# A change to a kernel

A Trainium2 kernel in Tile for eight cores. Each change is traced through the code before it is run; then its result is given, and at the end why.

## The inputs

From the reference program:

~~~python
kernel_name = 'mk_early_fusion_d1_tok_img1024_r4_d589b7'
~~~

The reference program's inputs, by name, type and shape, before any split over the cores:

~~~text
x: bfloat16 [32, 96, 96, 3]
txt: bfloat16 [32, 128, 256]
L0_tok_W: bfloat16 [256, 768]
L0_tok_b: bfloat16 [256]
L0_attn_W_Q: bfloat16 [256, 256]
L0_attn_W_K: bfloat16 [256, 256]
L0_attn_W_V: bfloat16 [256, 256]
L0_ffn_g_info: bfloat16 [12, 2, 256]
L0_ffn_W_qkv: bfloat16 [256, 768]
L0_ffn_W_proj: bfloat16 [256, 256]
L0_ffn_b_proj: bfloat16 [256]
~~~

## The kernel

This version passes the check below. Parts that the changes do not touch are left out, as marked.

~~~python
import numpy as np
import ml_dtypes
from contextlib import ExitStack
from concourse import mybir, bass
from concourse.libnrt import PhysicalAddress, get_dma_mask_from_physical, logical_to_physical_core_id
BF = mybir.dt.bfloat16
F32 = mybir.dt.float32
AF = mybir.ActivationFunctionType
ALU = mybir.AluOpType
AX = mybir.AxisListType
ET_ = mybir.EngineType
S = 164
SA = slice(100, 228)
def acol(bi):
    return slice(100, 164) if bi == 0 else slice(0, 64)
def bcol(bi):
    return slice(0, 100) if bi == 0 else slice(64, 164)
def babs(bi):
    return slice(0, 100) if bi == 0 else slice(228, 328)
def sabs(bi):
    return slice(164 * bi, 164 * bi + 164)
NA = 64
NB = 100
REG = 5
LIMIT = 120.0
def input_shard_spec():
    c8 = ("core_a", "core_b", "hbm")
    return {"x": (c8, None, None, None), "txt": (c8, None, None)}
def _consts():
    bf = ml_dtypes.bfloat16
    ident = np.eye(128, dtype=np.float32)
    maskA = np.full((128, 128), -1e30, np.float32)
    for bi in range(2):
# ... lines 34 to 54 left out
    for bi in range(2):
# ... lines 56 to 66 left out
def _rep():
    r = np.zeros((128, 4, 128), np.float32)
    for j in range(4):
        for g in range(4):
            for c in range(2):
                r[32 * j + 16 * c + g, g, 32 * j + 16 * c : 32 * j + 16 * c + 16] = 1
    return r.astype(ml_dtypes.bfloat16)
def kernel(tc, ins, outs):
    nc = tc.nc
    out = outs[0]
    V, A, G, T, SP = nc.vector, nc.scalar, nc.gpsimd, nc.tensor, nc.sync
# ... lines 78 to 80 left out
    with tc.sbuf_pool(name="sb", bufs=1) as pool, tc.sbuf_pool(name="wk", bufs=3) as wk, tc.psum_pool(name="ps", bufs=1) as pp:
        def sb(shape, dt, name):
            return pool.tile(shape, dt, name=name)
        def psm(shape, dt=F32):
            return pp.tile(shape, dt, name="jk", tag="jk", bufs=1)
# ... lines 86 to 91 left out
        txB = sb([NB, 4, 256], BF, "txB")
# ... lines 93 to 103 left out
        mv = [sb([128, 6, 2], F32, f"mv{l}") for l in range(2)]
# ... lines 105 to 110 left out
        G.affine_select(out=ident_t[:], in_=ident_t[:], pattern=[[-1, 128]], compare_op=ALU.is_equal, fill=0.0, base=0, channel_multiplier=1)
        for m, q in ((4, G), (0, A), (1, SP), (5, G), (2, A), (3, SP)):
            q.dma_start(out=xi[m // 3][24 * (m % 3) : 24 * (m % 3) + 24], in_=xv[m])
        A.dma_start(out=txB[:], in_=txt[:, 28:128, :].rearrange("b t d -> t b d"))
        for bi in range(2):
            [A, SP][bi].dma_start(out=txA[64 * bi : 64 * bi + 36], in_=ins["L0_tok_b"].rearrange("(o z k) -> o z k", o=1, z=1).broadcast_to([36, 2, 256]))
            [A, SP][bi].dma_start(out=txA[64 * bi + 36 : 64 * bi + 64], in_=txt.rearrange("(p i) t d -> i t p d", i=2)[bi, 0:28])
        G.dma_start(out=wq[:], in_=ins["L0_attn_W_Q"].rearrange("(c p) k -> p c k", p=128))
        G.dma_start(out=wk_[:], in_=ins["L0_attn_W_K"].rearrange("(c p) k -> p c k", p=128))
# ... lines 120 to 128 left out
        G.dma_start(out=gb[:], in_=ins["L0_ffn_g_info"][0, 0:1, :].broadcast_to([128, 256]))
        SP.dma_start(out=wqkv[:], in_=ins["L0_ffn_W_qkv"].rearrange("(c p) k -> p c k", p=128))
        G.dma_start(out=bp[:], in_=ins["L0_ffn_b_proj"].rearrange("(o k) -> o k", o=1).broadcast_to([128, 256]))
# ... lines 132 to 136 left out
        ident = ident_t[:]
# ... lines 138 to 152 left out
        h2B = sb([NB, 4, 256], F32, "h2B")
        lnT = sb([128, 2, 2, 2 * S], BF, "lnT")
        ln2T = sb([128, 2, 2, 356], BF, "ln2T")
        rstd = [sb([128, 6], F32, f"rstd{l}") for l in range(2)]
        def mi(l, t):
            return t if l == 0 else (3 * t if t < 2 else 3 * ((t - 2) // 2) + 1 + t % 2)
        MAN = {ET_.PE, ET_.DVE, ET_.Activation, ET_.Pool}
        def cl(t):
            return ((t, SA) if t < 2 else ((t - 2) // 2, babs(t % 2)))
        def rows(t):
            return 128 if t < 2 else NB
        GT = sb([128, 2, 2, 2 * S], BF, "GT")
# ... lines 165 to 171 left out
        WT = sb([128, 6, 256], BF, "WT")
        WQT = sb([128, 2, 256], BF, "WQT")
        WKT = sb([128, 2, 256], BF, "WKT")
        M = sb([128, 2, 256], BF, "M")
# ... lines 176 to 191 left out
        EA = [sb([128, 16, S], BF, f"EA{p}") for p in range(2)]
        EB = [sb([NB, 16, S], BF, f"EB{b}") for b in range(4)]
# ... lines 194 to 205 left out
        def dgl(z):
            return bass.AP(tensor=z.tensor, offset=z.offset, ap=[list(z.ap[0]), list(z.ap[1]), [33, 4], [16, 2]])
# ... lines 208 to 211 left out
        def h2b(t):
            return h2bA[:, t] if t < 2 else h2bB[:, t - 2]
        def bsum(t):
            return (None, t, 128) if t < 2 else (t % 2, (t - 2) // 2, NB)
# ... lines 216 to 221 left out
        H = S // 2
        def robust():
            rw = lambda shape, dt, name: wk.tile(shape, dt, name=name, bufs=1)
# ... lines 225 to 297 left out
        CY = 0.515e-3
        HOP = {"P": 0.21, "V": 0.15, "A": 0.15, "G": 0.15, "X": 0.1}
        XC = {"P": 0.55, "V": 0.8, "A": 0.55, "G": 0.85}
        NBUF = {"pm": 3, "pst": 2}
        class Ps:
            def __init__(s, tag, shape, dt=F32):
                s.tag, s.shape, s.dt, s.t = tag, shape, dt, None
            def __getitem__(s, k):
                return s.t[k]
        def op(e, fn, r=(), w=(), d=None, bonus=0.0, wt=0.9):
            if isinstance(e, str):
                e = {e: d}
            ops.append(dict(e=e, fn=fn, r=list(r), w=list(w), bonus=bonus, wt=wt, i=len(ops)))
        def vd(n, half=False):
            return 0.065 + n * (0.00052 if half else 0.00104)
        def ad(n):
            return 0.055 + n * 0.000833
        def pd(*cols):
            return sum(max(0.027, c * CY) for c in cols)
        def schedule(arrive, t0):
# ... lines 318 to 342 left out
            for o in ops:
                for x in o["deps"]:
                    succ[x].append(o["i"])
            for o in reversed(ops):
# ... lines 347 to 349 left out
            free = {"P": t0, "V": 10.4, "A": t0, "G": 13.7}
            fin, eng, order = {}, {}, []
            todo = set(range(len(ops)))
            slots = {k: [] for k in NBUF}
            while todo:
                cand = []
                for i in todo:
                    o = ops[i]
                    if any(x not in fin for x in o["deps"]):
                        continue
                    base = o["arr"]
                    if o["alloc"] is not None and o["alloc"].tag in NBUF:
                        tg = o["alloc"].tag
                        if len(slots[tg]) >= NBUF[tg]:
                            old = slots[tg][-NBUF[tg]]
                            if any(x not in fin for x in old.ops):
                                continue
                            base = max([base] + [fin[x] + HOP[eng[x][0]] for x in old.ops])
                    for e, d in o["e"].items():
                        st = base
                        for x in o["deps"]:
                            same = eng[x] == e
                            h = (0.0 if e == "P" else 0.1) if same else HOP[eng[x][0]]
                            st = max(st, fin[x] + h)
                        st = st if e == "X" else max(st, free[e])
# ... lines 375 to 379 left out
                s0 = min(c[0] for c in cand)
                best = None
                for c in cand:
                    if c[0] <= s0 + WIN:
                        key = (c[2], c[1])
                        if best is None or key < best[0]:
                            best = (key, c)
                st, en, _, i, e = best[1]
                alt = [c for c in cand if c[3] == i]
                st, en, _, i, e = min(alt, key=lambda c: c[1])
                todo.discard(i)
                fin[i], eng[i] = en, e
                if e == "X":
                    for k in free:
                        free[k] = max(free[k] + 0.45, en)
                else:
                    free[e] = en
                if ops[i]["alloc"] is not None and ops[i]["alloc"].tag in NBUF:
                    slots[ops[i]["alloc"].tag].append(ops[i]["alloc"])
                order.append((st, en, i, e))
            return order
        def replay(arrive, t0, seq):
            schedule(arrive, t0)
            free = {"P": t0, "V": 10.4, "A": t0, "G": 13.7}
            fin, eng, order = {}, {}, []
            for o in ops:
                for k in o["r"]:
# ... lines 407 to 409 left out
            for tok in seq.split():
                i, e = int(tok[:-1]), tok[-1]
                o = ops[i]
                st = o["arr"]
                if o["alloc"] is not None and o["alloc"].tag in NBUF:
                    sl = slots[o["alloc"].tag]
                    if len(sl) >= NBUF[o["alloc"].tag]:
                        st = max([st] + [fin[x] + HOP[eng[x]] for x in sl[-NBUF[o["alloc"].tag]].ops])
                    sl.append(o["alloc"])
                for x in o["deps"]:
                    st = max(st, fin[x] + ((0.0 if e == "P" else 0.1) if eng[x] == e else HOP[eng[x]]))
                d = o["e"][e]
                for k in o["r"]:
                    if isinstance(k, Ps):
                        for x in k.rd:
                            if eng[x] != e:
                                st = max(st, fin[x] + HOP[eng[x]])
                        k.rd.append(i)
                if e == "X":
                    for k in free:
                        free[k] = max(free[k], st) + XC[k]
                else:
# ... lines 432 to 434 left out
                    free[e] = st + d
                fin[i], eng[i] = st + d, e
                order.append((st, st + d, i, e))
            return order
        KROB, BS, WIN, CAP = 14, 10, 0.12, 1.0
        JUNK, NEED, DUMP = True, 9000, True
        ORDER = ""
        ARR = dict(tokW=11.9, xi0=12.92, xi1=13.13, wq=13.53, txB=14.15, wk_=14.66, txA=15.14, gb=15.05, bp=15.34, c1=15.9, wv=16.3, cf=16.73, wqkv=17.92, wps=19.1, rep=20.7)
        F_ = {}
        def big(name, shape, dt):
            F_[name] = sb(shape, dt, name)
            return F_[name]
        def wcopy(eng, o, i_):
            if eng == "A":
                A.activation(o, i_, AF.Copy)
            else:
                V.tensor_copy(out=o, in_=i_)
        def either(n, half=False):
            return {"V": vd(n, half), "A": ad(n)}
        for half in range(2):
            pt = Ps("pm", [128, 3, 2, 128], BF)
            def f(pt=pt, half=half):
                for kk in range(3):
                    for o in range(2):
                        k = half * 3 + kk
                        T.transpose(pt[:, kk, o], tokW[:, o, k * 128 : (k + 1) * 128], ident)
            op("P", lambda e, f=f: f(), ["tokW"], [pt], pd(*[128] * 6), 20)
            op({"V": 0.47, "A": 0.69}, lambda e, pt=pt, half=half: wcopy(e, WT[:, half * 3 : half * 3 + 3], pt[:].rearrange("p k o c -> p k (o c)")), [pt], [f"WT{half}"], bonus=20)
        for i in range(2):
            pt = Ps("pm", [128, 6, 72], BF)
            def f(pt=pt, i=i):
                xf = xi[i][:].rearrange("p a b -> p (a b)")
                for k in range(6):
                    T.transpose(pt[:, k], xf[:, k * 128 : (k + 1) * 128], ident[0:72, 0:72])
            op("P", lambda e, f=f: f(), [f"xi{i}"], [pt], pd(*[72] * 6), 20)
            for m_ in range(3):
                def g(e, pt=pt, i=i, m_=m_):
                    m = 3 * i + m_
                    o = xT[:].rearrange("p k (b u) -> p k b u", b=4)[:, :, :, m : m + 31 : 6]
                    wcopy(e, o, pt[:, :, 24 * m_ : 24 * m_ + 24].rearrange("p k (b n) -> p k b n", b=4))
                op("VA"[i], g, [pt], [f"xT{i}{m_}"], (0.215, 0.175)[i], 20)
        phs = []
        xks = [f"xT{i}{m}" for i in range(2) for m in range(3)]
        for p in range(2):
            ph = Ps("pst", [128, 2, 512])
            def f(e, ph=ph, p=p):
                o = ph[:, 0, 0:256]
                for k in range(6):
                    T.matmul(o, xT[:, k, 128 * p : 128 * p + 128], WT[:, k], start=k == 0, stop=False)
            op("P", f, xks + ["WT0", "WT1"], [ph, f"ph{p}"], pd(*[256] * 6), 12 - 6 * p)
            op("P", lambda e, ph=ph, p=p: T.matmul(ph[:, 0, 0:256], ident, txA[:, p], start=False, stop=True), ["txA", f"ph{p}"], [ph], pd(256), 12 - 6 * p)
            phs.append(ph)
        for w, dst, nm in ((wq, WQT, "wq"), (wk_, WKT, "wk_")):
            pt = Ps("pm", [128, 2, 2, 128], BF)
            def f(e, pt=pt, w=w):
                for d in range(2):
                    for i in range(2):
                        T.transpose(pt[:, d, i], w[:, i, d * 128 : (d + 1) * 128], ident)
            op("P", f, [nm], [pt], pd(*[128] * 4), 5)
            op(either(512, True), lambda e, pt=pt, dst=dst: wcopy(e, dst[:], pt[:].rearrange("p k o c -> p k (o c)")), [pt], [nm + "T"], bonus=5)
        pm = Ps("pm", [128, 2, 256])
        def f(e, pm=pm):
            for i in range(2):
                for d in range(2):
                    T.matmul(pm[:, i], WQT[:, d, i * 128 : (i + 1) * 128], WKT[:, d], start=d == 0, stop=d == 1)
        op("P", f, ["wqT", "wk_T"], [pm], pd(*[256] * 4), 5)
        def f(e, pm=pm):
            if e == "A":
                A.activation(M[:], pm[:], AF.Copy, scale=1.0 / 16.0)
            else:
                V.tensor_scalar(M[:], pm[:], 1.0 / 16.0, None, op0=ALU.mult)
        op(either(512), f, [pm], ["M"], bonus=5)
        def stats(l, t, src, n, key, bonus):
            st = big(f"st{l}{t}", [128, 6], F32)
            op("V", lambda e: V.bn_stats(out=st[:n], in_=src()), [key], [f"st{l}{t}"], 0.335, bonus)
            op("V", lambda e: V.bn_aggr(out=mv[l][:n, mi(l, t)], in_=st[:n]), [f"st{l}{t}"], [f"mv{l}{t}"], 0.075, bonus)
        def rstd_(l, ts, bonus):
            c = sorted(mi(l, t) for t in ts)
            assert c == list(range(c[0], c[-1] + 1))
            c = slice(c[0], c[-1] + 1)
            op("A", lambda e: A.activation(rstd[l][:, c], mv[l][:, c, 1], AF.Ln, bias=eps[:]), [f"mv{l}{t}" for t in ts], [f"rl{l}{t}" for t in ts], 0.19, bonus)
            op("A", lambda e: A.activation(rstd[l][:, c], rstd[l][:, c], AF.Exp, scale=-0.5), [f"rl{l}{t}" for t in ts], [f"rstd{l}{t}" for t in ts], 0.10, bonus)
        xns = {}
        B0_ = (11, 7)
        def normed(l, t, src, n, key, bonus, psum=False, eng="V"):
            xn = big(f"xn{l}{t}", [128, 256], BF)
            i = mi(l, t)
            deps = [key, f"mv{l}{t}", f"rstd{l}{t}"]
            if eng == "A":
                nb = big(f"nb{l}{t}", [128, 1], F32)
                op("V", lambda e: V.scalar_tensor_tensor(nb[:n], mv[l][:n, i, 0:1], -1.0, rstd[l][:n, i : i + 1], op0=ALU.mult, op1=ALU.mult), deps[1:], [f"nb{l}{t}"], 0.07, bonus)
                op("A", lambda e: A.activation(xn[:n], src(), AF.Identity, scale=rstd[l][:n, i : i + 1], bias=nb[:n]), deps + [f"nb{l}{t}"], [f"xn{l}{t}"], 0.49, bonus)
            else:
                dv = 0.45 if psum else 0.26 if l == 0 else 0.33
                op({"V": dv} if psum else {"V": dv, "G": 1.19}, lambda e: (G if e == "G" else V).tensor_scalar(xn[:n], src(), mv[l][:n, i, 0:1], rstd[l][:n, i : i + 1], op0=ALU.subtract, op1=ALU.mult), deps, [f"xn{l}{t}"], bonus=bonus)
            xns[l, t] = xn
        def flips(l, p, dst, bonus):
            ptB = Ps("pm", [128, 2, 2, 128], BF)
            def f(e):
                for b in range(2):
                    for c in range(2):
                        T.transpose(ptB[:, b, c, :NB], xns[l, 2 + 2 * p + b][:NB, c * 128 : (c + 1) * 128], ident[:NB, :NB])
            op("P", f, [f"xn{l}{2 + 2 * p}", f"xn{l}{3 + 2 * p}"], [ptB], pd(*[100] * 4), bonus, 0.6)
            def g(e):
                o = dst[:, :, p].rearrange("p c s -> p c s")
                o = bass.AP(tensor=o.tensor, offset=o.offset, ap=[list(o.ap[0]), list(o.ap[1]), [228, 2], [1, NB]])
                wcopy(e, o, ptB[:].rearrange("p b c s -> p c b s")[:, :, :, :NB])
            op(either(400, True), g, [ptB], [f"lnTB{l}{p}"], bonus=bonus)
            ptA = Ps("pm", [128, 2, 128], BF)
            def f(e):
                for c in range(2):
                    T.transpose(ptA[:, c], xns[l, p][:, c * 128 : (c + 1) * 128], ident)
            op("P", f, [f"xn{l}{p}"], [ptA], pd(128, 128), bonus)
            op(either(256, True), lambda e: wcopy(e, dst[:, :, p, SA], ptA[:]), [ptA], [f"lnTA{l}{p}"], bonus=bonus)
        for p in range(2):
            for b in range(2):
                stats(0, 2 + 2 * p + b, lambda b=b, p=p: txB[:, 2 * p + b], NB, "txB", B0_[p])
            rstd_(0, [2 + 2 * p, 3 + 2 * p], B0_[p])
        B0 = (12, 8)
        for p in range(2):
            stats(0, p, lambda p=p: phs[p][:, 0, 0:256], 128, phs[p], B0[p])
            rstd_(0, [p], B0[p])
        for p in range(2):
            for b in range(2):
                normed(0, 2 + 2 * p + b, lambda b=b, p=p: txB[:, 2 * p + b], NB, "txB", B0[p] - 2, eng="G" if p == 1 else "V")
            normed(0, p, lambda p=p: phs[p][:, 0, 0:256], 128, phs[p], B0[p], psum=True)
            op("A", lambda e, p=p: A.activation(hA[:, p], phs[p][:, 0, 0:256], AF.Copy), [phs[p]], [f"hA{p}"], ad(256), B0[p] - 5)
        for p in range(2):
            flips(0, p, lnT, B0[p])
        vA1 = big("vA1", [128, 2, 272], BF)
        vB1 = big("vB1", [NB, 4, 272], BF)
        G.memset(vA1[:, :, 256:257], 1.0)
        G.memset(vB1[:, :, 256:257], 1.0)
        w1 = {}
        for p in range(2):
            bo = B0[p]
            lk = [f"lnTA0{p}", f"lnTB0{p}"]
            for j in range(2):
                pg = Ps("pm", [128, 2 * S])
                def f(e, pg=pg, p=p, j=j):
                    for i in range(2):
                        T.matmul(pg[:], M[:, i, j * 128 : (j + 1) * 128], lnT[:, i, p], start=i == 0, stop=i == 1)
                op("P", f, lk + ["M"], [pg], pd(328, 328), bo)
                op(either(328), lambda e, pg=pg, p=p, j=j: wcopy(e, GT[:, j, p], pg[:]), [pg], [f"GT{p}{j}"], bonus=bo)
            pv = Ps("pm", [128, 2, 256])
            def f(e, pv=pv, p=p):
                for i in range(2):
                    for c in range(2):
                        T.matmul(pv[:NB, i], lnT[:, c, p, babs(i)], wv[:, c], start=c == 0, stop=c == 1)
            op("P", f, [lk[1], "wv"], [pv], pd(*[256] * 4), bo)
            op(either(512), lambda e, pv=pv, p=p: wcopy(e, vB1[:, 2 * p : 2 * p + 2, 0:256], pv[:NB]), [pv], [f"vB{p}"], bonus=bo)
            pv = Ps("pm", [128, 256])
            def f(e, pv=pv, p=p):
                for c in range(2):
                    T.matmul(pv[:], lnT[:, c, p, SA], wv[:, c], start=c == 0, stop=c == 1)
            op("P", f, [lk[0], "wv"], [pv], pd(256, 256), bo)
            op(either(256), lambda e, pv=pv, p=p: wcopy(e, vA1[:, p, 0:256], pv[:]), [pv], [f"vA{p}"], bonus=bo)
            sA, sB = Ps("pm", [128, 128]), Ps("pm", [128, 2, S])
            def f(e, sA=sA, p=p):
                T.matmul(sA[:], ident, maskA, start=True, stop=False)
                for c in range(2):
                    T.matmul(sA[:], GT[:, c, p, SA], lnT[:, c, p, SA], start=False, stop=c == 1)
            op("P", f, lk + [f"GT{p}0", f"GT{p}1", "c1"], [sA], pd(128, 128, 128), bo)
            def f(e, sB=sB, p=p):
                for bi in range(2):
                    T.matmul(sB[:NB, bi], ident[:NB, :NB], maskB[:NB, bi], start=True, stop=False)
                    for c in range(2):
                        T.matmul(sB[:NB, bi], GT[:, c, p, babs(bi)], lnT[:, c, p, sabs(bi)], start=False, stop=c == 1)
            op("P", f, lk + [f"GT{p}0", f"GT{p}1", "c1"], [sB], pd(*[164] * 6), bo)
            nmA, nmB = big(f"nmA{p}", [128, 1], F32), big(f"nmB{p}", [NB, 2], F32)
            pA, pB = big(f"pA{p}", [128, 128], BF), big(f"pB{p}", [NB, 2, S], BF)
            op("V", lambda e, nmA=nmA, sA=sA: V.tensor_reduce(out=nmA[:], in_=sA[:], axis=AX.X, op=ALU.max, negate=True), [sA], [f"nmA{p}"], 0.2, bo)
            op("A", lambda e, nmA=nmA, sA=sA, pA=pA: A.activation(pA[:], sA[:], AF.Exp, bias=nmA[:]), [sA, f"nmA{p}"], [f"pA{p}"], 0.25, bo)
            op("V", lambda e, nmB=nmB, sB=sB: V.tensor_reduce(out=nmB[:], in_=sB[:NB], axis=AX.X, op=ALU.max, negate=True), [sB], [f"nmB{p}"], 0.406, bo)
            def f(e, nmB=nmB, sB=sB, pB=pB):
                for bi in range(2):
                    A.activation(pB[:, bi], sB[:NB, bi], AF.Exp, bias=nmB[:, bi : bi + 1])
            op("A", f, [sB, f"nmB{p}"], [f"pB{p}"], 0.56, bo)
            pt = Ps("pm", [128, 428], BF)
            def f(e, pt=pt, pA=pA, pB=pB):
                T.transpose(pt[:, 0:128], pA[:], ident)
                T.transpose(pt[:, 128 : 128 + NB], pB[:].rearrange("p b s -> p (b s)")[:, SA], ident[:NB, :NB])
                for bi in range(2):
                    T.transpose(pt[:NB, 228 + NB * bi : 328 + NB * bi], pB[:, bi, bcol(bi)], ident[:NB, :NB])
            op("P", f, [f"pA{p}", f"pB{p}"], [pt], pd(128, 100, 100, 100), bo, 0.6)
            PT = big(f"PT{p}", [128, 428], BF)
            def f(e, pt=pt, PT=PT):
                wcopy(e, PT[:, 0:228], pt[:, 0:228])
                wcopy(e, PT[:NB, 228:428], pt[:NB, 228:428])
            op({"V": 0.36, "A": 0.46}, f, [pt], [f"PT{p}"], bonus=bo)
            po, poB = Ps("pm", [128, 272]), Ps("pst", [128, 2, 512])
            def f(e, po=po, PT=PT, p=p):
                T.matmul(po[:, 0:257], PT[:, 0:128], vA1[:, p, 0:257], start=True, stop=True)
            op("P", f, [f"PT{p}", f"vA{p}"], [po], pd(257), bo)
            def f(e, poB=poB, PT=PT, p=p):
                for bi in range(2):
                    T.matmul(poB[:NB, bi, 0:257], PT[64 * bi : 64 * bi + 64, 128:228], vA1[64 * bi : 64 * bi + 64, p, 0:257], start=True, stop=False)
                for bi in range(2):
                    T.matmul(poB[:NB, bi, 0:257], PT[:NB, 228 + NB * bi : 328 + NB * bi], vB1[:, 2 * p + bi, 0:257], start=False, stop=True)
            op("P", f, [f"PT{p}", f"vA{p}", f"vB{p}"], [poB], pd(257, 257, 257, 257) + 0.08, bo)
            ri = big(f"ri{p}", [128, 3], F32)
            op("V", lambda e, ri=ri, po=po: V.reciprocal(ri[:, 0:1], po[:, 256:257]), [po], [f"riA{p}"], 0.08, bo)
            op("V", lambda e, ri=ri, poB=poB: V.reciprocal(ri[:NB, 1:3], poB[:NB, :, 256]), [poB], [f"riB{p}"], 0.08, bo)
            def f(e, po=po, ri=ri, p=p):
                V.scalar_tensor_tensor(h2A[:, p], po[:, 0:256], ri[:, 0:1], hA[:, p], op0=ALU.mult, op1=ALU.add)
            op("V", f, [po, f"riA{p}", f"hA{p}"], [f"h2{p}"], 0.4, bo)
            stats(1, p, lambda p=p: h2A[:, p], 128, f"h2{p}", bo)
            for k in range(2):
                b = 2 * p + k
                def f(e, poB=poB, ri=ri, b=b, k=k):
                    V.scalar_tensor_tensor(h2B[:, b], poB[:NB, k, 0:256], ri[:NB, k + 1 : k + 2], txB[:, b], op0=ALU.mult, op1=ALU.add)
                op("V", f, [poB, f"riB{p}"], [f"h2{2 + b}"], 0.4, bo)
                stats(1, 2 + b, lambda b=b: h2B[:, b], NB, f"h2{2 + b}", bo)
            rstd_(1, [p, 2 + 2 * p, 3 + 2 * p], bo)
            normed(1, 2 + 2 * p, lambda p=p: h2B[:, 2 * p], NB, f"h2{2 + 2 * p}", bo)
            normed(1, 3 + 2 * p, lambda p=p: h2B[:, 2 * p + 1], NB, f"h2{3 + 2 * p}", bo)
            normed(1, p, lambda p=p: h2A[:, p], 128, f"h2{p}", bo)
            flips(1, p, ln2T, bo)
        op("G", lambda e: G.tensor_tensor(g2[:], gb[:], gb[:], op=ALU.mult), ["gb"], ["g2"], 0.63, 0)
        for c in range(2):
            op({"G": 0.63, "V": 0.33}, lambda e, c=c: (G if e == "G" else V).tensor_tensor(gw[:, c], wqkv[:, c, 0:256], gb[:], op=ALU.mult), ["gb", "wqkv"], [f"gw{c}"])
        op("V", lambda e: V.tensor_reduce(out=gs[:], in_=g2[:].rearrange("p (h d) -> p h d", h=16), axis=AX.X, op=ALU.add), ["g2"], ["gs"], 0.335, -20)
        op("A", lambda e: A.activation(gs[:], gs[:], AF.Ln), ["gs"], ["gsl"], 0.2, 0)
        op("A", lambda e: A.activation(gs[:], gs[:], AF.Exp, scale=-0.5), ["gsl"], ["gsr"], 0.2, 0)
        op("V", lambda e: V.tensor_reduce(out=wg[:], in_=gw[:].rearrange("p c (h d) -> p c h d", h=16), axis=AX.X, op=ALU.add), ["gw0", "gw1"], ["wg0"], 0.6, -20)
        op("G", lambda e: G.tensor_tensor(wg[:], wg[:], gs[:, None, :].broadcast_to([128, 2, 16]), op=ALU.mult), ["wg0", "gsr"], ["wg"], 0.15, 0)
        op("G", lambda e: G.tensor_copy(out=wgp[:, :, 0], in_=wg[:]), ["wg"], ["wgp0"], 0.15, 0)
        op("G", lambda e: G.tensor_tensor(wgp[:, :, 1], wg[:], wgp[:, :, 0], op=ALU.subtract), ["wg", "wgp0"], ["wgp"], 0.15, 0)
        BQ = (12, 9)
        pds_ = {}
        for p in range(2):
            lk = [f"lnTA1{p}", f"lnTB1{p}", "wqkv"]
            for j in range(2):
                for w in range(2):
                    pqt = Ps("pm", [128, 1, 512]) if w == 0 else Ps("pst", [128, 2, 512])
                    pq = lambda pqt=pqt: pqt[:, 0, 0 : 2 * S]
                    def f(e, pq=pq, p=p, w=w, j=j):
                        for c in range(2):
                            T.matmul(pq(), wqkv[:, c, 256 * w + j * 128 : 256 * w + (j + 1) * 128], ln2T[:, c, p, 0 : 2 * S], start=c == 0, stop=c == 1)
                    op("P", f, lk, [pqt], pd(328, 328), BQ[p])
                    if w == 0:
                        op(either(328), lambda e, pq=pq, p=p, j=j: wcopy(e, qT[:, j, p], pq()), [pqt], [f"qT{p}{j}"], bonus=BQ[p])
                        def f(e, pq=pq, p=p, j=j):
                            if e == "A":
                                A.activation(q2[:, j, p, 0 : 2 * S], pq(), AF.Square)
                            else:
                                V.tensor_tensor(q2[:, j, p, 0 : 2 * S], qT[:, j, p], qT[:, j, p], op=ALU.mult)
                        op({"A": ad(328), "V": 0.25}, f, [pqt, f"qT{p}{j}"], [f"q2{p}{j}"], bonus=BS + 4)
                    else:
                        for kk, sc_, nm in ((kE, ke, "kE"), (kO, ko, "kO")):
                            def f(e, pq=pq, p=p, j=j, kk=kk, sc_=sc_):
                                if e == "V":
                                    V.tensor_scalar(kk[:, j, p], pq(), sc_, None, op0=ALU.mult)
                                else:
                                    A.activation(kk[:, j, p], pq(), AF.Copy, scale=sc_)
                            op({"V": 0.44, "A": 0.45}, f, [pqt, "cf"], [f"{nm}{p}{j}"], bonus=BQ[p])
            for z, kk in enumerate((kE, kO)):
                op({"G": 1.38, "V": 0.45}, lambda e, z=z, kk=kk, p=p: (G if e == "G" else V).tensor_tensor(k2[z][:, p], kk[:, :, p], kk[:, :, p], op=ALU.mult), [f"k{'EO'[z]}{p}{j}" for j in range(2)], [f"k2{z}{p}"], bonus=2)
            ts = (p, 2 + 2 * p, 3 + 2 * p)
            for t in ts:
                pv = Ps("pm", [128, 256])
                def f(e, pv=pv, t=t):
                    n = rows(t)
                    p_, cols = cl(t)
                    for c in range(2):
                        T.matmul(pv[:n], ln2T[:, c, p_, cols], wqkv[:, c, 512:768], start=c == 0, stop=c == 1)
                op("P", f, lk, [pv], pd(256, 256) + 0.08, -8)
                op(either(256), lambda e, pv=pv, t=t: wcopy(e, (v2A[:, t] if t < 2 else v2B[:, t - 2]).rearrange("p h d -> p (h d)"), pv[: rows(t)]), [pv], [f"v2{t}"], bonus=-8)
            ps = Ps("pm", [128, 3, 48])
            pds_[p] = ps
            def f(e, ps=ps, p=p):
                for i, sl in enumerate((SA, slice(0, 128), slice(228, 356))):
                    for z in range(2):
                        for c in range(2):
                            T.matmul(ps[:, i, 0:16], ln2T[:, c, p, sl], wgp[:, c, z], start=c == 0 and z == 0, stop=c == 1 and z == 1)
                    for j in range(2):
                        T.matmul(ps[:, i, 16 + 8 * j : 24 + 8 * j], q2[:, j, p, sl], bones, start=True, stop=True)
            op("P", f, lk + ["wgp", f"q2{p}0", f"q2{p}1", "c1"], [ps], 0.5, BS, 0.1)
            def f(e, p=p, ps=ps):
                A.activation(rq[:, p], ps[:, :, 16:32], AF.Ln)
                A.activation(rq[:, p], rq[:, p], AF.Exp, scale=-0.5)
            op("A", f, [ps], [f"rq{p}"], 0.32, BS)
            op("V", lambda e, p=p, ps=ps: V.tensor_tensor(cs[:, p], ps[:, :, 0:16], rq[:, p], op=ALU.mult), [ps, f"rq{p}"], [f"cs{p}"], 0.12, BS)
            op("V", lambda e, p=p: V.tensor_reduce(out=sim[:, p], in_=cs[:, p], axis=AX.X, op=ALU.add), [f"cs{p}"], [f"sim{p}"], 0.12, BS)
        sims = ["sim0", "sim1"]
        op("V", lambda e: V.tensor_tensor(sp[:, 0], sim[:].rearrange("p a b -> p (a b)"), pen, op=ALU.add), sims + ["cf"], ["sp0"], 0.075, BS)
        op("V", lambda e: V.tensor_tensor(sp[:, 1], pen, sim[:].rearrange("p a b -> p (a b)"), op=ALU.subtract), sims + ["cf"], ["sp1"], 0.075, BS)
        op("V", lambda e: V.tensor_reduce(out=ext[:], in_=sp[:], axis=AX.X, op=ALU.max), ["sp0", "sp1"], ["ext"], 0.08, BS)
        px = Ps("pm", [2, 128])
        op("P", lambda e: T.transpose(px[:], ext[:], identf), ["ext"], [px], 0.21, BS)
        op("V", lambda e: V.tensor_reduce(out=mm[:], in_=px[:], axis=AX.X, op=ALU.max), [px], ["mm"], 0.2, BS)
        cc_ = {}
        def f(e):
            cc = stack.enter_context(tc.collective(replica_groups=[list(range(8))], shared_outs=[every[:], recvA[:], recvB[:]], sems=7))
            cc_["cc"] = cc
            inc = cc.remote_dma_broadcast_einops(every[:], mm[:], remote_sem=cc.sems[0], repeat="R p f -> S p R f")
            cc.wait_inc(cc.sems[0], inc, acquire=[every[:]])
        op("G", f, ["mm"], ["every"], 0.68, BS)
        op("V", lambda e: V.tensor_reduce(out=gm[:], in_=every[:].rearrange("p r f -> p f r"), axis=AX.X, op=ALU.max), ["every"], ["gm"], 0.08, BS)
        pb = Ps("pm", [128, 1])
        op("P", lambda e: T.matmul(pb[:], coef, gm[:], start=True, stop=True), ["gm", "cf"], [pb], 0.18, BS)
        op("V", lambda e: V.tensor_copy(out=thr[:], in_=pb[:]), [pb], ["thr"], 0.07, BS)
        op("V", lambda e: V.scalar_tensor_tensor(mk[:, :, 0], sim[:].rearrange("p a b -> p (a b)"), thr[:], regm, op0=ALU.is_gt, op1=ALU.max), ["thr"] + sims, ["mk0"], 0.13, BS)
        op("V", lambda e: V.scalar_tensor_tensor(mk[:, :, 1], sim[:].rearrange("p a b -> p (a b)"), thr[:], regm, op0=ALU.is_le, op1=ALU.max), ["thr"] + sims, ["mk1"], 0.13, BS)
        pn = Ps("pst", [128, 2, 512])
        def f(e):
            for p in range(2):
                for j in range(2):
                    r = 64 * p + 32 * j
                    T.matmul(pn[r : r + 32, 0, 0 : 2 * S], bones32, q2[:, j, p, 0 : 2 * S], start=True, stop=True)
            for z in range(2):
                for p in range(2):
                    for j in range(2):
                        r = 64 * p + 32 * j
                        T.matmul(pn[r : r + 32, 1, 0 : 2 * S], bones32, k2[z][:, p, j], start=z == 0, stop=z == 1, skip_group_check=True)
        op("P", f, ["q200", "q201", "q210", "q211", "k200", "k201", "k210", "k211"], [pn], pd(328, 328, 328), BS)
        op("V", lambda e: V.tensor_reduce(out=nrm[:], in_=pn[:, :, 0 : 2 * S], axis=AX.XY, op=ALU.max), [pn], ["nrm"], 0.75, BS - 4)
        pf = Ps("pm", [1, 128])
        op("P", lambda e: T.transpose(pf[:], nrm[:], identf), ["nrm"], [pf], 0.21, BS)
        op("V", lambda e: V.tensor_reduce(out=nrm1[:], in_=pf[:], axis=AX.X, op=ALU.max), [pf], ["nrm1"], 0.2, BS)
        op("V", lambda e: V.tensor_scalar(flag[:], nrm1[:], LIMIT, None, op0=ALU.is_gt), ["nrm1"], ["flag"], 0.07, BS)
        for t in range(6):
            op({"G": 0.62, "V": 0.33}, lambda e, t=t: (G if e == "G" else V).tensor_tensor(h2b(t), h2A[:, t] if t < 2 else h2B[:, t - 2], bp[: rows(t)], op=ALU.add), [f"h2{t}", "bp"], [f"h2b{t}"], bonus=-10)
        units = [(0, t, u) for u in range(4) for t in range(3)] + [(1, t, u) for u in range(4) for t in range(2)] + [(1, 2, u) for u in range(4)]
        def exps(lo, hi):
            for k in range(lo, hi):
                p, t, u = units[k]
                ps = Ps("pst", [128, 2, 512])
                def f(e, ps=ps, p=p, t=t, u=u):
                    j = u // 2
                    for ee in range(2):
                        kk = kE if ee == 0 else kO
                        for r in range(2):
                            rg = 32 * ((2 * u) % 4 + r)
                            if t == 0:
                                for bi in range(2):
                                    T.matmul(ps[64 * bi : 64 * bi + 64, r, ee * S : (ee + 1) * S], kk[rg : rg + 32, j, p, 100 + 64 * bi : 164 + 64 * bi], qT[rg : rg + 32, j, p, sabs(bi)], start=True, stop=True)
                            else:
                                T.matmul(ps[:NB, r, ee * S : (ee + 1) * S], kk[rg : rg + 32, j, p, babs(t - 1)], qT[rg : rg + 32, j, p, sabs(t - 1)], start=True, stop=True)
                b_ = 12 - 0.5 * k
                op("P", f, [f"qT{p}{u // 2}", f"kE{p}{u // 2}", f"kO{p}{u // 2}"], [ps], 0.2 if t else 0.3, b_, 0.3)
                def f(e, ps=ps, p=p, t=t, u=u):
                    n = 128 if t == 0 else NB
                    dst = EA[p] if t == 0 else EB[2 * p + t - 1]
                    A.activation(dst[:, 4 * u : 4 * u + 4].rearrange("p (r e) s -> p r (e s)", r=2), ps[:n, :, 0 : 2 * S], AF.Exp, scale=0.25)
                op("A", f, [ps], [f"E{p}{t}{u}"], 0.605, b_)
        KEYS = [f"E{p}{t}{u}" for p in range(2) for t in range(3) for u in range(4)]
        exps(0, 24)
        def f(e):
            bad = nc.values_load(flag[0:1, 0:1], min_val=0, max_val=1)
            with tc.If(bad != 0, preferred_fallthrough_block=False):
                robust()
        op("X", f, ["flag", "mk0", "mk1"] + [f"v2{t}" for t in range(6)], ["rob"] + [f"v2{t}" for t in range(6)] + [f"h2b{t}" for t in range(6)], 0.45, 4)
        op("V", lambda e: V.tensor_copy(out=mk4[:, :, :, 0], in_=mk[:, :, 1:2].broadcast_to([128, 6, 4])), ["mk1"], ["mk4a"], 0.08, 7)
        op("V", lambda e: V.tensor_copy(out=mk4[:, :, :, 1], in_=mk[:, :, 0:1].broadcast_to([128, 6, 4])), ["mk0"], ["mk4b"], 0.08, 7)
# ... lines 790 to 794 left out
        for bi in range(2):
            kr = slice(64 * bi, 64 * bi + 64)
            op({"V": 0.08, "G": 0.15}, lambda e, kr=kr, bi=bi: (G if e == "G" else V).tensor_copy(out=dgl(mrA[kr, bi].rearrange("p q f -> p q f")), in_=mk[kr, 0:4:3, None, :].broadcast_to([64, 2, 4, 2])), ["mk0", "mk1", "mrAo"], [f"mrA{bi}"], bonus=7)
        for p in range(2):
            op({"V": 0.08, "G": 0.15}, lambda e, p=p: (G if e == "G" else V).tensor_copy(out=dgl(mrB[:, p]), in_=mk[:NB, 3 * p + 1 : 3 * p + 3, None, :].broadcast_to([NB, 2, 4, 2])), ["mk0", "mk1", "mrBz"], [f"mrB{p}"], bonus=7)
        for p in range(2):
            op({"V": 0.27, "G": 0.8}, lambda e, p=p: (G if e == "G" else V).tensor_copy(out=mn[:, p].rearrange("p t (a c d) -> p (t a) c d", c=2, d=16), in_=mk4[:, 3 * p : 3 * p + 3].rearrange("p t j c -> p (t j) c")[:, :, :, None].broadcast_to([128, 12, 2, 16])), ["mk4a", "mk4b"], [f"mn{p}"], bonus=6 - 4 * p)
        for t in (0, 2, 3, 1, 4, 5):
            n = rows(t)
            bo = 6 if t in (0, 2, 3) else 0
            for bi in range(2) if t < 2 else (0,):
                kr = slice(64 * bi, 64 * bi + 64) if t < 2 else slice(0, NB)
                def f(e, t=t, kr=kr, bi=bi):
                    vv = v2A[kr, t] if t < 2 else v2B[:, t - 2]
                    d = vmA[2 * t + bi][kr] if t < 2 else vmB[t - 2]
                    for cls in range(2):
                        (G if e == "G" else V).tensor_scalar(d[:, :, cls], vv, mk[kr, mi(1, t), cls : cls + 1], None, op0=ALU.mult)
                op({"V": 0.4, "G": 1.79}, f, ["mk0", "mk1", f"v2{t}"] + ([f"vmz{2 * t + bi}"] if t < 2 else []), [f"vm{t}{bi}"], bonus=bo)
        def src_(b):
            p, bi = b // 2, b % 2
            return ((vmA[b][:], mrA[:, bi, p], EA[p][:]), (vmB[b][:], mrB[:, p, bi], EB[b][:]))
        for b in range(4):
            p, bi = b // 2, b % 2
            bo = 4 - 2.0 * b
            pd_ = Ps("pm", [128, S])
            for gh in range(2):
                ek = [f"E{p}{t}{u}" for t in (0, 1 + bi) for u in (2 * gh, 2 * gh + 1)]
                def f(e, pd_=pd_, b=b, gh=gh, p=p, bi=bi):
                    for t, (l, m, r) in enumerate(src_(b)):
                        for g in (2 * gh, 2 * gh + 1):
                            for j in range(4):
                                T.matmul(pd_[32 * j : 32 * j + 32], m[:, 32 * g : 32 * g + 32], r[:, 4 * g + j], start=t == 0 and g == 0, stop=False, skip_group_check=True)
                    if gh:
                        T.matmul(pd_[:, acol(bi)], mn[:, p, 0], bigA[:, 64 * bi : 64 * bi + 64], start=False, stop=True, skip_group_check=True)
                        T.matmul(pd_[:, bcol(bi)], mn[:NB, p, 1 + bi], bigB[:NB], start=False, stop=True, skip_group_check=True)
                if gh:
                    op("P", f, ek + [f"D{b}", f"mrA{bi}", f"mrB{p}", f"mn{p}", "rob", "c1"], [pd_], pd(328, 328, 164) + 0.1, bo, 0.6)
                else:
                    op("P", f, ek + [f"mrA{bi}", f"mrB{p}", "rob"], [pd_, f"D{b}"], pd(328, 328) + 0.1, bo, 0.6)
            Rf, Rb = big(f"Rf{b}", [128, S], F32), big(f"Rb{b}", [128, S], BF)
            def f(e, Rf=Rf, Rb=Rb, pd_=pd_):
                A.activation(Rf[:], pd_[:], AF.Ln)
                A.activation(Rb[:], Rf[:], AF.Exp, scale=-1.0)
            op("A", f, [pd_], [f"R{b}"], 0.57, bo + 2)
            rc = slice(acol(bi).start, acol(bi).start + REG)
            op({"V": 0.075, "G": 0.2}, lambda e, Rb=Rb, rc=rc: (G if e == "G" else V).tensor_scalar(Rb[:, rc], Rb[:, rc], 0.5, None, op0=ALU.mult), [f"R{b}"], [f"Rr{b}"], bonus=bo + 2)
            for gh in range(2):
                ek = [f"E{p}{t}{u}" for t in (0, 1 + bi) for u in (2 * gh, 2 * gh + 1)]
                po, pr = Ps("pm", [128, 2, S]), Ps("pm", [128, 2, S])
                def f(e, po=po, b=b, gh=gh):
                    for gg in range(2):
                        for t, (l, m, r) in enumerate(src_(b)):
                            for j in range(4):
                                h = 8 * gh + 4 * gg + j
                                T.matmul(po[32 * j : 32 * j + 32, gg], l[:, h].rearrange("p c d -> p (c d)"), r[:, h], start=t == 0, stop=t == 1, skip_group_check=True)
                op("P", f, ek + [f"vm{p}{bi}", f"vm{2 + b}0", "rob"], [po], pd(328, 328) + 0.1, bo, 0.6)
                def f(e, pr=pr, Rb=Rb, gh=gh):
                    for gg in range(2):
                        T.matmul(pr[:, gg], rep[:, 2 * gh + gg], Rb[:], start=True, stop=True)
                op("P", f, [f"Rr{b}", "rep"], [pr], pd(328) + 0.05, bo)
                RS = big(f"RS{b}{gh}", [128, 2, S], BF)
                op(either(328), lambda e, RS=RS, pr=pr: wcopy(e, RS[:], pr[:]), [pr], [f"RS{b}{gh}"], bonus=bo)
                op("V", lambda e, RS=RS, po=po, p=p, gh=gh, bi=bi: V.tensor_tensor(oT[:, p, 2 * gh : 2 * gh + 2, sabs(bi)], po[:], RS[:], op=ALU.mult), [po, f"RS{b}{gh}"], [f"oTr{b}{gh}"], 0.41, bo)
        def proj(rows_, lhs, keys, dst, add, t, bo, tail):
            pj = Ps("pm", [128, 256])
            for gh in range(2):
                def f(e, pj=pj, gh=gh):
                    for g in (2 * gh, 2 * gh + 1):
                        T.matmul(pj[rows_], lhs(g), wps[:, g], start=g == 0, stop=g == 3)
                op("P", f, [f"oTr{b}{gh}" for b in keys] + ["wps"], [pj], pd(256, 256) + 0.07, bo)
            op("V", lambda e, pj=pj: V.tensor_tensor(dst, pj[rows_], add(), op=ALU.add), [pj, f"h2b{t}"], [f"rc{tail}"], 0.335, bo)
            op("G", lambda e: send(*tail), [f"rc{tail}"], [f"out{tail}"], 0.1, bo)
# ... lines 867 to 902 left out
        with tc.manual_schedule(engines=MAN):
            with stack:
                jk = None
                pe = 9.3
                TICK = 3.413
                real, gap = {}, {}
                q_ = 9.3
                def spread_(d, a, b, v):
                    while b - a > 1e-9:
                        k = int(a / TICK)
                        c = min(b, (k + 1) * TICK)
                        d[k] = d.get(k, 0) + v * (c - a)
                        a = c
# ... lines 916 to 926 left out
                for st, en, i, e in order:
                    o = ops[i]
                    if e in "PX" and JUNK and st - pe > 0.02 and st > 9.4:
# ... lines 930 to 934 left out
                        if jk is None and n_:
                            jk = pp.tile([128, 512], F32, name="jk", tag="jk", bufs=1)
# ... lines 937 to 945 left out
                    if o["alloc"] is not None:
                        k = o["alloc"]
                        k.t = pp.tile(k.shape, k.dt, name=k.tag, tag=k.tag, bufs=NBUF[k.tag])
                    o["fn"](e)
~~~

## The check

Each version is built for the chip and then run in the instruction-level simulator with its race detector on. The run must end, and the outputs must be finite and agree with the reference within bounds. A version can fail by a data race, a semaphore race, a deadlock, NaN or inf, wrong values, a read of memory that it has not written, or a refusal by the build. The simulator fills memory that was never written with NaN and refuses most reads of bytes that still belong to an earlier tile. Tile gives a tile its slot at its first write; tiles of one tag take their slots in the order in which the code first writes them, while other ready work may be reordered; a deadlock over slots is found when the kernel is built.

## Change 1, to the kernel above

~~~diff
--- before.py
+++ after.py
@@ -522,8 +522,13 @@
             deps = [key, f"mv{l}{t}", f"rstd{l}{t}"]
             if eng == "A":
                 nb = big(f"nb{l}{t}", [128, 1], F32)
-                op("V", lambda e: V.scalar_tensor_tensor(nb[:n], mv[l][:n, i, 0:1], -1.0, rstd[l][:n, i : i + 1], op0=ALU.mult, op1=ALU.mult), deps[1:], [f"nb{l}{t}"], 0.07, bonus)
-                op("A", lambda e: A.activation(xn[:n], src(), AF.Identity, scale=rstd[l][:n, i : i + 1], bias=nb[:n]), deps + [f"nb{l}{t}"], [f"xn{l}{t}"], 0.49, bonus)
+                op({"V": 0.07, "G": 0.15}, lambda e: (G if e == "G" else V).tensor_scalar(nb[:n], mv[l][:n, i, 0:1], rstd[l][:n, i : i + 1], -1.0, op0=ALU.mult, op1=ALU.mult), deps[1:], [f"nb{l}{t}"], bonus=bonus)
+                def f(e):
+                    if e == "A":
+                        A.activation(xn[:n], src(), AF.Identity, scale=rstd[l][:n, i : i + 1], bias=nb[:n])
+                    else:
+                        V.tensor_scalar(xn[:n], src(), mv[l][:n, i, 0:1], rstd[l][:n, i : i + 1], op0=ALU.subtract, op1=ALU.mult)
+                op({"A": 0.35, "V": 0.45}, f, deps + [f"nb{l}{t}"], [f"xn{l}{t}"], bonus=bonus)
             else:
                 dv = 0.45 if psum else 0.26 if l == 0 else 0.33
                 op({"V": dv} if psum else {"V": dv, "G": 1.19}, lambda e: (G if e == "G" else V).tensor_scalar(xn[:n], src(), mv[l][:n, i, 0:1], rstd[l][:n, i : i + 1], op0=ALU.subtract, op1=ALU.mult), deps, [f"xn{l}{t}"], bonus=bonus)
@@ -606,48 +611,51 @@
             op("V", lambda e, nmA=nmA, sA=sA: V.tensor_reduce(out=nmA[:], in_=sA[:], axis=AX.X, op=ALU.max, negate=True), [sA], [f"nmA{p}"], 0.2, bo)
             op("A", lambda e, nmA=nmA, sA=sA, pA=pA: A.activation(pA[:], sA[:], AF.Exp, bias=nmA[:]), [sA, f"nmA{p}"], [f"pA{p}"], 0.25, bo)
             op("V", lambda e, nmB=nmB, sB=sB: V.tensor_reduce(out=nmB[:], in_=sB[:NB], axis=AX.X, op=ALU.max, negate=True), [sB], [f"nmB{p}"], 0.406, bo)
-            def f(e, nmB=nmB, sB=sB, pB=pB):
+            sm = big(f"sm{p}", [NB, 2], F32)
+            def f(e, nmB=nmB, sB=sB, pB=pB, sm=sm):
                 for bi in range(2):
-                    A.activation(pB[:, bi], sB[:NB, bi], AF.Exp, bias=nmB[:, bi : bi + 1])
+                    A.activation(pB[:, bi], sB[:NB, bi], AF.Exp, bias=nmB[:, bi : bi + 1], accum_out=sm[:, bi : bi + 1])
             op("A", f, [sB, f"nmB{p}"], [f"pB{p}"], 0.56, bo)
-            pt = Ps("pm", [128, 428], BF)
-            def f(e, pt=pt, pA=pA, pB=pB):
-                T.transpose(pt[:, 0:128], pA[:], ident)
-                T.transpose(pt[:, 128 : 128 + NB], pB[:].rearrange("p b s -> p (b s)")[:, SA], ident[:NB, :NB])
+            dB = big(f"dB{p}", [NB, 2, NB], BF)
+            op("V", lambda e, sm=sm: V.reciprocal(sm[:], sm[:]), [f"pB{p}"], [f"sm{p}"], 0.08, bo)
+            for bi in range(2):
+                op({"V": 0.12, "G": 0.3}, lambda e, sm=sm, dB=dB, bi=bi: (G if e == "G" else V).tensor_scalar(dB[:, bi], ident[:NB, :NB], sm[:, bi : bi + 1], None, op0=ALU.mult), [f"sm{p}"], [f"dB{p}{bi}"], bonus=bo)
+            pt = Ps("pm", [128, 428])
+            def f(e, pt=pt, pA=pA, pB=pB, dB=dB):
+                T.matmul(pt[:, 0:128], pA[:], ident, start=True, stop=True)
                 for bi in range(2):
-                    T.transpose(pt[:NB, 228 + NB * bi : 328 + NB * bi], pB[:, bi, bcol(bi)], ident[:NB, :NB])
-            op("P", f, [f"pA{p}", f"pB{p}"], [pt], pd(128, 100, 100, 100), bo, 0.6)
+                    T.matmul(pt[64 * bi : 64 * bi + 64, 128 : 128 + NB], pB[:, bi, acol(bi)], dB[:, bi], start=True, stop=True)
+                    T.matmul(pt[:NB, 228 + NB * bi : 328 + NB * bi], pB[:, bi, bcol(bi)], dB[:, bi], start=True, stop=True)
+            op("P", f, [f"pA{p}", f"pB{p}", f"dB{p}0", f"dB{p}1"], [pt], pd(128, 100, 100, 100, 100), bo, 0.6)
             PT = big(f"PT{p}", [128, 428], BF)
             def f(e, pt=pt, PT=PT):
                 wcopy(e, PT[:, 0:228], pt[:, 0:228])
                 wcopy(e, PT[:NB, 228:428], pt[:NB, 228:428])
-            op({"V": 0.36, "A": 0.46}, f, [pt], [f"PT{p}"], bonus=bo)
+            op({"V": 0.57, "A": 0.46}, f, [pt], [f"PT{p}"], bonus=bo)
             po, poB = Ps("pm", [128, 272]), Ps("pst", [128, 2, 512])
             def f(e, po=po, PT=PT, p=p):
                 T.matmul(po[:, 0:257], PT[:, 0:128], vA1[:, p, 0:257], start=True, stop=True)
             op("P", f, [f"PT{p}", f"vA{p}"], [po], pd(257), bo)
             def f(e, poB=poB, PT=PT, p=p):
                 for bi in range(2):
-                    T.matmul(poB[:NB, bi, 0:257], PT[64 * bi : 64 * bi + 64, 128:228], vA1[64 * bi : 64 * bi + 64, p, 0:257], start=True, stop=False)
+                    T.matmul(poB[:NB, bi, 0:256], ident[:NB, :NB], txB[:, 2 * p + bi], start=True, stop=False)
                 for bi in range(2):
-                    T.matmul(poB[:NB, bi, 0:257], PT[:NB, 228 + NB * bi : 328 + NB * bi], vB1[:, 2 * p + bi, 0:257], start=False, stop=True)
-            op("P", f, [f"PT{p}", f"vA{p}", f"vB{p}"], [poB], pd(257, 257, 257, 257) + 0.08, bo)
+                    T.matmul(poB[:NB, bi, 0:256], PT[64 * bi : 64 * bi + 64, 128:228], vA1[64 * bi : 64 * bi + 64, p, 0:256], start=False, stop=False)
+                for bi in range(2):
+                    T.matmul(poB[:NB, bi, 0:256], PT[:NB, 228 + NB * bi : 328 + NB * bi], vB1[:, 2 * p + bi, 0:256], start=False, stop=True)
+            op("P", f, [f"PT{p}", f"vA{p}", f"vB{p}", "txB"], [poB], pd(*[256] * 6) + 0.08, bo)
             ri = big(f"ri{p}", [128, 3], F32)
             op("V", lambda e, ri=ri, po=po: V.reciprocal(ri[:, 0:1], po[:, 256:257]), [po], [f"riA{p}"], 0.08, bo)
-            op("V", lambda e, ri=ri, poB=poB: V.reciprocal(ri[:NB, 1:3], poB[:NB, :, 256]), [poB], [f"riB{p}"], 0.08, bo)
             def f(e, po=po, ri=ri, p=p):
                 V.scalar_tensor_tensor(h2A[:, p], po[:, 0:256], ri[:, 0:1], hA[:, p], op0=ALU.mult, op1=ALU.add)
             op("V", f, [po, f"riA{p}", f"hA{p}"], [f"h2{p}"], 0.4, bo)
             stats(1, p, lambda p=p: h2A[:, p], 128, f"h2{p}", bo)
             for k in range(2):
-                b = 2 * p + k
-                def f(e, poB=poB, ri=ri, b=b, k=k):
-                    V.scalar_tensor_tensor(h2B[:, b], poB[:NB, k, 0:256], ri[:NB, k + 1 : k + 2], txB[:, b], op0=ALU.mult, op1=ALU.add)
-                op("V", f, [poB, f"riB{p}"], [f"h2{2 + b}"], 0.4, bo)
-                stats(1, 2 + b, lambda b=b: h2B[:, b], NB, f"h2{2 + b}", bo)
+                stats(1, 2 + 2 * p + k, lambda k=k, poB=poB: poB[:NB, k, 0:256], NB, poB, bo)
             rstd_(1, [p, 2 + 2 * p, 3 + 2 * p], bo)
-            normed(1, 2 + 2 * p, lambda p=p: h2B[:, 2 * p], NB, f"h2{2 + 2 * p}", bo)
-            normed(1, 3 + 2 * p, lambda p=p: h2B[:, 2 * p + 1], NB, f"h2{3 + 2 * p}", bo)
+            for k in range(2):
+                normed(1, 2 + 2 * p + k, lambda k=k, poB=poB: poB[:NB, k, 0:256], NB, poB, bo, psum=True, eng="A")
+            op({"A": 0.48, "V": 0.6}, lambda e, p=p, poB=poB: wcopy(e, h2B[:, 2 * p : 2 * p + 2], poB[:NB, :, 0:256]), [poB], [f"h2{2 + 2 * p}", f"h2{3 + 2 * p}"], bonus=bo - 4)
             normed(1, p, lambda p=p: h2A[:, p], 128, f"h2{p}", bo)
             flips(1, p, ln2T, bo)
         op("G", lambda e: G.tensor_tensor(g2[:], gb[:], gb[:], op=ALU.mult), ["gb"], ["g2"], 0.63, 0)
~~~

### Trace

1. The hunks, in order.
   - Hunk 1, in `normed`, branch `eng == "A"`: `nb` moves from V's `scalar_tensor_tensor` to a `tensor_scalar` on V or G. The write of `xn` goes to A or V through a local `f(e)`.
   - Hunk 2a: new `sm{p}` [100,2] F32, filled by `accum_out` in the exps of `pB` and inverted in place. New `dB{p}` [100,2,100] BF, made from `ident` and `sm`.
   - Hunk 2b: `pt` (tag pm) goes from BF to F32 [128,428], and its transposes become matmuls.
   - Hunk 2c: `poB` (tag pst) gets an identity matmul of `txB`, loses column 256, and is now 256 columns wide per bank.
   - Hunk 2d: `riB` and the two `scalar_tensor_tensor` writes of `h2B` go. `stats` and `normed` read `poB` directly, and one copy writes `h2B`.

2. `nb`: `tensor_scalar(nb[:n], mv[l][:n, i, 0:1], rstd[l][:n, i : i + 1], -1.0, mult, mult)` gives mean * rstd * -1, the product formed before. All operands are F32 in SBUF, so G is legal. Reads are keyed `deps[1:]` = mv and rstd, both written by earlier ops. On A, xn = x*rstd - mean*rstd; on V, xn = (x-mean)*rstd. These are the same number.

3. Does the closure `f` inside `normed` capture a variable that moves on? `xn`, `i`, `nb`, `src`, `n` are locals of each call, and callers pass `lambda k=k, poB=poB`. Bound per call. The op offers only A and V, so GpSimd never gets a PSUM operand there, as the Trainium skill's page on PSUM requires.

4. Is the accumulated denominator the old one? Old: column 256 of `poB` summed 64 A keys plus 100 B keys of batch bi against ones. New: `accum_out=sm[:, bi : bi + 1]` sums `pB[:, bi]` over all S = 164 columns. For bi=0, columns 0:100 are B and 100:164 are A; for bi=1, 0:64 are A and 64:164 are B. The set matches. The sum is taken in fp32 on the exps before BF rounding, a difference below the rounding of the weights. The ScalarE tables page says the accumulator output adds the fp32 results along the free dim, so each bi has its own sum.

5. Who writes `sm` before it is read? Both columns are written by the op that writes key `pB{p}`; the reciprocal reads `pB{p}` and writes `sm{p}`; each `dB` op reads `sm{p}`; the transposing op reads `dB{p}0` and `dB{p}1`. Every row has max 0 after the bias, so each sum is at least about 1 and the reciprocal is finite. Tile orders the A, V, G and PE accesses by tile history.

6. `pt` shape: 428*4 = 1712 bytes, inside one 2048-byte bank, so pm keeps 3 banks. With pst at 2 slots of 4 KiB (4 banks) and jk at 1, the total stays 8 banks.

7. `pt` contents. `T.matmul(pt[:, 0:128], pA[:], ident)` is pA transposed.
   - bi=0: lhsT `pB[:, 0, 100:164]` (100 by 64), rhs `dB[:, 0]` (100 by 100), output partitions 0:64, columns 128:228. Element [m,n] = pB[n,m]/sum[n].
   - bi=1: lhsT `pB[:, 1, 0:64]`, output partitions 64:128.

   The old source was the flat slice 100:228 of (b s), which is the same 64 + 64 columns. The second matmul takes `bcol(bi)`, 100 columns, to `pt[:NB, 228:328]` and `328:428`. The copies read `pt[:, 0:228]` and `pt[:NB, 228:428]`; every one of those elements is written.

8. Do five `start=True` matmuls in one bank spoil each other? `first_mm` clears bits and not data, and each of the five is also `stop=True` with no later accumulation. Columns are disjoint, except 128:228, which is split by partition into 0:64 and 64:128. All contract from partition 0, so these are column tiles and not separate row tiles. Nothing is lost.

9. `poB`: index bi strides 512 F32, so batch 0 is one bank and batch 1 the next. Order in the op: identity into bank 0 with start, identity into bank 1 with start, 64-row matmul into bank 0, 64-row matmul (rows 64:128) into bank 1, then the 100-row matmuls with stop. Each bank has a single open group, and all three writes cover rows 0:100 and columns 0:256. The second and third accumulate where the first set the bits.

10. Row tiles: the 64-row matmuls at rows 0 and 64 are issued next to each other. The PSUM page says different row tiles must not meet in one bank; here they target banks 0 and 1. The neighbours with K=100 start at row 0 and span rows of both halves, so they cannot sit beside a 64-row tile as a disjoint row tile.

11. Value: `poB` = txB + sum of (p/sum)*v, equal to the former `h2B`. `dB` in BF rounds 1/sum by up to about 0.2 percent, alongside weights already in BF. The attention term gains an error of that size. Could it flip a comparison of `sim` with `thr`? That cannot be excluded, but the rounding of `PT`, `vA1` and `lnT` was already of the same order. A residual risk stays.

12. `txB` is BF and multiplied by `ident` into F32, so the residual arrives exactly. The key `"txB"` was added to the reads of that op.

13. Readers of `poB`: `bn_stats` on V, `normed` on A or V, and the copy into `h2B`, each keyed by `poB`. One PSUM input per V instruction is kept. A and V reading one bank together would collide, yet Tile serializes two engines on one bank within a tensor. The layer-0 tiles `phs` are read by V and A in the same manner.

14. `h2B`: `wcopy(e, h2B[:, 2 * p : 2 * p + 2], poB[:NB, :, 0:256])` writes blocks 2p and 2p+1 under keys `h2{2+2p}` and `h2{3+2p}`. p=0 gives h22, h23; p=1 gives h24, h25. The `h2b` loop reads `h2{t}` and `h2B[:, t - 2]`, so t=2 reads block 0. Names and blocks agree. `riB` has no reader left in the printed code, and `ri[:, 0:1]` is still written for `h2A`.

15. Can the longer hold of `poB` lock the slots? Release now waits for `rstd_(1, [p, 2+2p, 3+2p])`, which needs `mv1{p}` from `h2A`, from `po` in tag pm. `po` needs a pm slot; pm holders on its path (`sA`, `sB`, `pt`, `pv`) drain on A or V with no new pst tile. The printed scheduler admits an allocation only when `any(x not in fin for x in old.ops)` is false, so the emitted order has all users of the old tile first. With `ORDER = ""` the choice between `schedule` and `replay` lies in left-out lines. No cycle follows from what is printed.

16. SBUF growth: `dB` 400 bytes twice, plus `sm` and four `nb` of a few bytes, about 1 KiB per partition. The total cannot be formed; the growth is small.

17. Weighing. The structural checks hold: the layout of `pt`, the bank groups of `poB`, keys and closures. The riskiest new access is the direct reading of `poB` by two engines while its slot is held; it is closed by `[poB]` in every reader's list and by Tile's bank ordering. What remains is the BF reciprocal acting on a thresholded mask, and the unseen scheduling lines. The forecast is a pass.

Verdict before the run: it passes the check (chance of passing: 85 in 100).

### Result

The version passed the check.

## Why change 1 passed

A near version read memory that it had not written, or went out of bounds:

~~~text
concourse.bass_interp.WorkerFailure: Worker process crashed during simulation: 1 (exit code 1), 2 (exit code 1), 3 (exit code 1), 4 (exit code 1), 5 (exit code 1), 6 (exit code 1), 7 (exit code 1), 8 (exit code 1)
Worker 1 raised RuntimeError: Attempt to read data for sbuf tensor sm0_257 (id: 109) accessed memory that's uninitialized
(The other workers' errors are in this exception's `raised`, and on stderr.)
~~~

From that version to this one:

~~~diff
--- before.py
+++ after.py
@@ -612,8 +612,8 @@
             op("A", lambda e, nmA=nmA, sA=sA, pA=pA: A.activation(pA[:], sA[:], AF.Exp, bias=nmA[:]), [sA, f"nmA{p}"], [f"pA{p}"], 0.25, bo)
             op("V", lambda e, nmB=nmB, sB=sB: V.tensor_reduce(out=nmB[:], in_=sB[:NB], axis=AX.X, op=ALU.max, negate=True), [sB], [f"nmB{p}"], 0.406, bo)
-            def f(e, nmB=nmB, sB=sB, pB=pB):
+            sm = big(f"sm{p}", [NB, 2], F32)
+            def f(e, nmB=nmB, sB=sB, pB=pB, sm=sm):
                 for bi in range(2):
                     A.activation(pB[:, bi], sB[:NB, bi], AF.Exp, bias=nmB[:, bi : bi + 1], accum_out=sm[:, bi : bi + 1])
-            sm = big(f"sm{p}", [NB, 2], F32)
             op("A", f, [sB, f"nmB{p}"], [f"pB{p}"], 0.56, bo)
             dB = big(f"dB{p}", [NB, 2, NB], BF)
~~~

The place most easily broken is the new denominator. `V.reciprocal(sm[:], sm[:])` may only read bytes that the exps filled through `accum_out=sm[:, bi : bi + 1]`. That holds when each deferred closure writes its own p's tile. Ops are only recorded while `for p in range(2)` runs; `o["fn"](e)` calls them later. The line that keeps it right is `def f(e, nmB=nmB, sB=sB, pB=pB, sm=sm):`, with `sm = big(f"sm{p}", [NB, 2], F32)` before it.

The near version had `def f(e, nmB=nmB, sB=sB, pB=pB):` and named `sm` only in its body. By call time that name meant the last trip's tile, `sm1`. Both trips' exps therefore accumulated into `sm1`, and nothing wrote `sm0` before its reciprocal read it. The reciprocal lambda binds `sm=sm`, so p=0 did read `sm0`: "sbuf tensor sm0_257 (id: 109) accessed memory that's uninitialized". The tensor's name fits this exactly. The move of the allocation line matters too: a default is evaluated at `def`, so the tile must exist first.

The deciding rule is Python's late binding, which comes from the code; the message confirms it. The rest holds because every element of `pt` and `poB` that is read is written first, and each of `poB`'s banks has one open group.

On a chip. No chip run of this version is shown, and a pass in the simulator leaves that open.

The trace in hindsight. Step 5 decided it in substance, by giving the writer of `sm` before each reader, but it took the writer from the key and never quoted the default `sm=sm`. Step 3 asked the closure question only for `normed`, so the closest risk went unasked. Step 17 then lists closures among the checks that hold, although only that one had been traced.

Step 10 holds. Its words on the K=100 matmuls are an inference from the rows they span. The issue order alone does not close the case: the last 64-row matmul (rows 64:128, bank 1) is followed by K=100 into bank 0, a different bank, but then by K=100 into bank 1.

The pass settles steps 11 and 15: values are within bounds and no slot deadlock was built. Step 15 rested partly on left-out lines, step 6's jk count on a printed shape.

To carry over. When a change adds a tile that a deferred closure inside a loop writes, check that the closure binds that trip's tile (here as a default, after its allocation), and that writer and reader bind the same trip's tile.
